# A change to a kernel

A Trainium2 kernel in raw Bass. Each change is traced through the code before it is run; then its result is given, and at the end why.

## The inputs

From the reference program:

~~~python
kernel_name = 'mk_hybrid_d1_jaxref_r8_71bbf6'
~~~

The reference program's inputs, by name, type and shape:

~~~text
L0_attn_a_in_features: float32 [8, 512, 128]
L0_attn_a_w_q: float32 [1024, 128]
L0_attn_a_w_k: float32 [1024, 128]
L0_attn_a_w_v: float32 [1024, 128]
L0_attn_a_w_o: float32 [128, 1024]
L0_attn_b_Wq: float32 [16, 128, 64]
L0_attn_b_Wk: float32 [16, 128, 64]
L0_attn_b_Wv: float32 [16, 128, 64]
L0_attn_b_Wo: float32 [1024, 128]
L0_attn_b_gamma: float32 [128]
L0_attn_b_beta: float32 [128]
L0_ffn_Win: float32 [128, 64]
L0_ffn_bin_: float32 [64]
L0_ffn_W1: float32 [64, 16]
L0_ffn_b1: float32 [64, 16]
L0_ffn_W2: float32 [64, 16]
L0_ffn_b2: float32 [64]
L0_ffn_Wout: float32 [64, 128]
L0_ffn_bout: float32 [128]
~~~

## The kernel

This version passes the check below. Parts that the changes do not touch are left out, as marked.

~~~python
from contextlib import ExitStack
import concourse.bass as bass
from concourse import mybir
F32 = mybir.dt.float32
F32R = mybir.dt.float32r
F16 = mybir.dt.float16
BF16 = mybir.dt.bfloat16
ALU = mybir.AluOpType
ACT = mybir.ActivationFunctionType
AX = mybir.AxisListType
P = 128
MASKED = -3.0e38
LN_EPS = 1e-5
LN_B_EPS = 1e-3
TINY = 1e-30
UNIT_ROWS = [(0, 1), (2,), (3,)]
NU = len(UNIT_ROWS)
SCORE_AT = {0: 0, 1: 256, 2: 0, 3: 0}
SCORE_N = {0: 256, 1: 256, 2: 384, 3: 512}
PAIR_AT = {0: 0, 1: 128, 2: 0, 3: 0}
def unit_blocks(u):
    return [(i, j) for i in UNIT_ROWS[u] for j in range(i + 1)]
def hybrid_kernel(nc, x_in, a_wq, a_wk, a_wv, a_wo, b_wq, b_wk, b_wv, b_wo, gamma, beta,
                  f_win, f_bin, f_w1, f_b1, f_w2, f_b2, f_wout, f_bout, out):
    B, S, D = x_in.shape
    H, _, E = b_wq.shape
    O = a_wq.shape[0]
    M, INNER = f_w1.shape
    QB = S // P
    NT = B * QB
    OC = O // P
    HP = H // 2
    PAIRS = B * HP
    J = INNER // 2
    SLOTS = 2 * HP
    assert D == P and S == 4 * P and 2 * E == P and 2 * M == P and H * E == O
    with ExitStack() as ctx:
        def sb(name, shape, dt=F32):
            return ctx.enter_context(nc.sbuf_tensor(name, shape, dt))
        sems = {}
        def sem(name):
            if name not in sems:
                sems[name] = ctx.enter_context(nc.semaphore(name))
            return sems[name]
        def wait(eng, name, count):
            if isinstance(count, int) and count <= 0:
                return
            eng.wait_ge(sem(name), count)
        wide = [ctx.enter_context(nc.psum_tensor(f"wide{i}", [P, 2, 512], F32)) for i in range(2)]
        bank = [wide[0][:, 0, :], wide[0][:, 1, :], wide[1][:, 0, :], wide[1][:, 1, :]]
        bank += [ctx.enter_context(nc.psum_tensor(f"bank{i}", [P, 512], F32))[:, :] for i in range(4, 8)]
# ... lines 52 to 59 left out
        beta_sb = sb("beta_sb", [P, P])
        bout_sb = sb("bout_sb", [P, P])
        win2 = sb("win2", [P, 2, M])
        wout2 = sb("wout2", [P, P])
# ... lines 64 to 71 left out
        vo_a = sb("vo_a", [P, P])
        wq_parts = sb("wq_parts", [P, HP, 2, P], F32R)
        wk_parts = sb("wk_parts", [P, HP, 2, P], F32R)
        wv_b_hi = sb("wv_b_hi", [P, O], F32R)
        wv_b_lo = sb("wv_b_lo", [P, O], F32R)
        wo_up = sb("wo_up", [P, HP, P])
        win_hi = sb("win_hi", [P, P], F32R)
        win_lo = sb("win_lo", [P, P], F32R)
# ... lines 80 to 93 left out
        def around_heads(name, shape, dt=F32):
            return around.enter_context(nc.sbuf_tensor(name, shape, dt))
# ... lines 96 to 107 left out
        q_sb = [sb(f"q_sb{k}", [P, S]) for k in range(2)]
        k_sb = [sb(f"k_sb{k}", [P, S]) for k in range(2)]
        ctx_sb = sb("ctx_sb", [P, QB, 2, E])
        ctx_t = sb("ctx_t", [P, S])
        ffn_s = sb("ffn_s", [P, S])
        ffn_g = sb("ffn_g", [P, S])
        def split_product(pe, dst, lhs_hi, lhs_lo, rhs_hi, rhs_lo, start=True, stop=True):
            pe.matmul(dst, lhs_hi, rhs_hi, start=start, stop=False)
            pe.matmul(dst, lhs_hi, rhs_lo, start=False, stop=False)
            return pe.matmul(dst, lhs_lo, rhs_hi, start=False, stop=stop)
        def scores(pe, dst, u, g_hi, g_lo, x_hi, x_lo, at):
            for i in UNIT_ROWS[u]:
                c, n = SCORE_AT[i], SCORE_N[i]
                split_product(pe, dst[:, c:c + n], g_hi[:, i * P:(i + 1) * P], g_lo[:, i * P:(i + 1) * P],
                              x_hi[:, bass.ds(at, n)], x_lo[:, bass.ds(at, n)], stop=False)
                last = pe.matmul(dst[:, c + i * P:c + (i + 1) * P], ident_bf[:, :], mask_bf[:, :],
                                 start=False, stop=True)
            return last
        def row_maxima(dve, src, u, neg_max):
            for i in UNIT_ROWS[u]:
                c = SCORE_AT[i]
                last = dve.tensor_reduce(neg_max[:, i:i + 1], src[:, c:c + (i + 1) * P], AX.X, ALU.max,
                                         negate=True)
            return last
        def exponentials(act, src, u, neg_max, sums):
            at = 0
            for i in UNIT_ROWS[u]:
                c, n = SCORE_AT[i], (i + 1) * P
                last = act.activation(prob[u][:, at:at + n], src[:, c:c + n], ACT.Exp,
                                      bias=neg_max[:, i:i + 1], accum_out=sums[:, i:i + 1])
                at += n
            return last
        def transposes(pe, dst, src, n):
            for k in range(n):
                last = pe.transpose(dst[:, k * P:(k + 1) * P], src[:, k * P:(k + 1) * P], ident[:, :])
            return last
        def weighted_values(pe, dst, u, v_hi, v_lo):
            k = 0
            for i, j in unit_blocks(u):
                blk = slice(k * P, (k + 1) * P)
                pe.matmul(dst(i), prob_t_hi[u][:, blk], v_hi(j), start=(j == 0), stop=False)
                pe.matmul(dst(i), prob_t_hi[u][:, blk], v_lo(j), start=False, stop=False)
                last = pe.matmul(dst(i), prob_t_lo[u][:, blk], v_hi(j), start=False, stop=(j == i))
                k += 1
            return last
        def prepare_loads_scalar(act):
            for k, (dst, src) in enumerate(a_loads):
                act.dma_start(dst, src).then_inc(sem(LOADED_QK_A if k < 2 else LOADED_A), 16)
        def prepare_loads_sync(sp):
            for dst, src in b_loads:
                sp.dma_start(dst, src).then_inc(sem(LOADED_B), 16)
            sp.wait_ge(sem("b2_zeroed"), 1)
            for dst, src in f_loads:
                sp.dma_start(dst, src).then_inc(sem(LOADED_F), 16)
        def prepare_gpsimd(pool):
            pool.memset(ident[:, :], 0.0).then_inc(sem("const_0"), 1)
# ... lines 164 to 242 left out
            def __init__(self, name, eps, applied=True):
                self.name, self.eps = name, eps
                self.stats = sb(f"{name}_stats", [P, QB, 6])
                self.mean_var = sb(f"{name}_mean_var", [P, QB, 2])
                self.neg_mean = sb(f"{name}_neg_mean", [P, QB])
                self.var_eps = sb(f"{name}_var_eps", [P, QB])
                self.rstd = sb(f"{name}_rstd", [P, QB])
                if applied:
                    self.y = sb(f"{name}_y", [P, QB, P])
                self.settle = sb(f"{name}_settle", [P, 2])
            def tokens(self):
                return self.y[:, :, :].rearrange("p a d -> p (a d)")
        def norm_statistics(dve, norm, src, n):
            for i in range(QB):
                last = dve.bn_stats(norm.stats[:, i, :], src(i))
            last.then_inc(sem(f"{norm.name}_st"), 1)
            wait(dve, f"{norm.name}_y", n)
            wait(dve, f"{norm.name}_st", n + 1)
            dve.memset(norm.settle[:, 0:1], 0.0)
            for i in range(QB):
                last = dve.bn_aggr(norm.mean_var[:, i, :], norm.stats[:, i, :])
            last.then_inc(sem(f"{norm.name}_mv"), 1)
        def norm_apply(pool, norm, src, n, free=()):
            name = norm.name
            wait(pool, f"{name}_mv", n + 1)
            pool.tensor_tensor(norm.neg_mean[:, :], norm.mean_var[:, :, 0], minus_one[:, :], ALU.mult)\
                .then_inc(sem(f"{name}_small"), 1)
            pool.tensor_tensor(norm.var_eps[:, :], norm.mean_var[:, :, 1], norm.eps[:, :], ALU.add)\
                .then_inc(sem(f"{name}_small"), 1)
            wait(pool, f"{name}_small", 3 * n + 2)
# ... lines 273 to 278 left out
            for i in range(QB):
                last = pool.tensor_scalar(norm.y[:, i, :], src(i), norm.neg_mean[:, i:i + 1], norm.rstd[:, i:i + 1],
                                          ALU.add, ALU.mult)
            last.then_inc(sem(f"{name}_y"), 1)
        ffn_norm = Norm("fn", ln_eps)
        ffn_xb = sb("ffn_xb", [P, 2 * QB, P])
        x_attn = sb("x_attn", [P, QB, P])
        x_ffn = sb("x_ffn", [P, QB, P])
        x_done = sb("x_done", [P, QB, P])
        def seq(b):
            return bass.ds(b * QB, QB)
        def ffn_project_pe(pe, bk, n, before=()):
            wait(pe, f"fn_y", n + 1)
            for s, c in before:
                wait(pe, s, c)
            transposes(pe, bk, ffn_norm.tokens(), QB)\
                .then_inc(sem("f_xt_ps"), 1)
        def ffn_s_pe(pe, bk, n):
            wait(pe, "f_xt_lo", n + 1)
            split_product(pe, bk[:, :], win_hi[:, :], win_lo[:, :], ffn_x_hi[:, :], ffn_x_lo[:, :])\
                .then_inc(sem("f_s_ps"), 1)
        def ffn_out_pe(pe, bk, n):
            wait(pe, "f_add", J * n + J)
            for i in range(QB):
                last = pe.matmul(bk[:, i * P:(i + 1) * P], ffn_g[:, i * P:(i + 1) * P], wout2[:, :],
                                 start=True, stop=True)
            last.then_inc(sem("f_o_ps"), 1)
        def ffn_xhi_act(act, bk, n):
            wait(act, "f_xt_ps", n + 1)
            wait(act, "f_s_ps", n)
            act.copy(ffn_x_hi[:, :], bk[:, :]).then_inc(sem("f_xt_hi"), 1)
        def ffn_xlo_dve(dve, bk, n):
            wait(dve, "f_xt_hi", n + 1)
            dve.tensor_tensor(ffn_x_lo[:, :], bk[:, :], ffn_x_hi[:, :].bitcast(F32), ALU.subtract)\
                .then_inc(sem("f_xt_lo"), 1)
        def ffn_s_act(act, bk, n):
            wait(act, "f_s_ps", n + 1)
            wait(act, "f_relu", J * n)
            act.activation(ffn_s[:, :], bk[:, :], ACT.Identity, bias=bin_2[:, 0:1]).then_inc(sem("f_s"), 1)
        def ffn_relu_act(act, n, j):
            if j == 0:
                wait(act, "f_s", n + 1)
            wait(act, "f_add", J * n + max(j - RELUS + 1, 0))
            act.activation(ffn_relu[:, j % RELUS, :], ffn_s[:, :], ACT.Relu, bias=b1_2[:, j:j + 1],
                           scale=w1_2[:, j:j + 1]).then_inc(sem("f_relu"), 1)
        def ffn_add_dve(dve, n, j):
            wait(dve, "f_relu", J * n + j + 1)
            if j == 0:
                wait(dve, "f_o_ps", n)
                dve.tensor_scalar(ffn_g[:, :], ffn_relu[:, 0, :], w2_2[:, 0:1], b2_2[:, 0:1], ALU.mult, ALU.add)\
                    .then_inc(sem("f_add"), 1)
            else:
                wait(dve, "f_add", J * n + j)
                dve.scalar_tensor_tensor(out=ffn_g[:, :], in0=ffn_relu[:, j % RELUS, :], scalar=w2_2[:, j:j + 1],
                                         in1=ffn_g[:, :], op0=ALU.mult, op1=ALU.add)\
                    .then_inc(sem("f_add"), 1)
        def ffn_xb_pool(pool, n, x_written):
            wait(pool, "f_x2", n - 1)
            wait(pool, *x_written)
            pool.tensor_tensor(ffn_xb[:, bass.ds(n % 2 * QB, QB), :], x_ffn[:, :, :], bout_sb[:, :].unsqueeze(1).broadcast_to([P, QB, P]), ALU.add)\
                .then_inc(sem("f_xb"), 1)
        def ffn_x_dve(dve, bk, n, free=()):
            wait(dve, "f_o_ps", n + 1)
            wait(dve, "f_xb", n + 1)
            wait(dve, "kept", 16 * n)
            for s, c in free:
                wait(dve, s, c)
            dve.tensor_tensor(x_done[:, :, :], bk[:, :].rearrange("p (a d) -> p a d", d=P), ffn_xb[:, bass.ds(n % 2 * QB, QB), :],
                              ALU.add)\
                .then_inc(sem("f_x2"), 1)
        at_norm = Norm("at", ln_eps)
# ... lines 350 to 354 left out
        SC, TR, GX, UO, FB = bank[0:3], bank[3:5], bank[5], bank[6], bank[7]
        def v_at(b):
            return b % 2 * S
        def holds(step, first, last):
            return not isinstance(step, int) or first <= step <= last
        def front_parts(b):
            return (holds(b, -2, B - 3), holds(b, -1, B - 2), holds(b, 0, B - 1), holds(b, 1, B),
                    holds(b, 2, B + 1), holds(b, 3, B + 2))
        def front_sync(sp, b):
            if holds(b, 0, B - 1):
                wait(sp, "at_x2", b)
                sp.dma_start(x_attn[:, :, :], x_tiles[:, seq(b), :]).then_inc(sem("x_in"), 16)
            if holds(b, 3, B + 2):
                wait(sp, "f_x2", b - 2)
                sp.dma_start(x_sb[:, seq(b - 3), :], x_done[:, :, :]).then_inc(sem("kept"), 16)
                sp.wait_ge(sem("consts"), 3)
                wait(sp, "bn_y", b - 2)
                sp.dma_start(y_res[:, seq(b - 3), :], b_norm.y[:, :, :]).then_inc(sem("y_res_in"), 16)
            if holds(b, -3, B - 4):
                wait(sp, "at_y", b + 3)
                sp.dma_start(x_next[:, :, :], x_tiles[:, seq(b + 3), :]).then_inc(sem("x_next_in"), 16)
        def front_tensor(pe, b):
            norm, attn_1, attn_2, ffn_1, ffn_2, turn = front_parts(b)
# ... lines 378 to 429 left out
            def relus(*js):
                if ffn_2:
                    for j in js:
                        ffn_relu_act(act, b - 2, j)
            def prob_t_scalar(u):
                if attn_2:
                    wait(act, "at_pt", NU * b + u + 1)
                    wait(act, "at_pv", NU * (b - 1) + u + 1)
                    w = len(unit_blocks(u)) * P
                    act.copy(prob_t_hi[u][:, 0:w], TR[u % 2][:, 0:w]).then_inc(sem("at_pt_hi"), 1)
# ... lines 440 to 473 left out
        def front_vector(dve, b):
            norm, attn_1, attn_2, ffn_1, ffn_2, turn = front_parts(b)
            def adds(*js):
                if ffn_2:
                    for j in js:
                        ffn_add_dve(dve, b - 2, j)
            def prob_t_vector(u):
                if attn_2:
                    wait(dve, "at_pt_hi", NU * b + u + 1)
                    w = len(unit_blocks(u)) * P
                    dve.tensor_tensor(prob_t_lo[u][:, 0:w], TR[u % 2][:, 0:w], prob_t_hi[u][:, 0:w], ALU.subtract)\
                        .then_inc(sem("at_pt_lo"), 1)
            for u in range(NU):
# ... lines 487 to 490 left out
                if u == 2 and turn:
                    ffn_x_dve(dve, FB, b - 3, free=[("bn_y", b - 3)])
                    wait(dve, "f_x2", b - 2)
                    norm_statistics(dve, b_norm, lambda i: x_done[:, i, :], b - 3)
            prob_t_vector(0)
            adds(3)
# ... lines 497 to 523 left out
            if attn_2:
# ... lines 525 to 533 left out
                for i in range(QB):
                    last = dve.scalar_tensor_tensor(out=x_ffn[:, i, :], in0=UO[:, i * P:(i + 1) * P],
                                                    scalar=at_scale[:, i:i + 1], in1=x_attn[:, i, :],
                                                    op0=ALU.mult, op1=ALU.add)
                last.then_inc(sem("at_x2"), 1)
                wait(dve, "at_x2", b + 1)
                norm_statistics(dve, ffn_norm, lambda i: x_ffn[:, i, :], b)
        def front_gpsimd(pool, b):
            norm, attn_1, attn_2, ffn_1, ffn_2, turn = front_parts(b)
            if ffn_1:
                ffn_xb_pool(pool, b - 1, ("at_x2", b))
            if turn:
                norm_apply(pool, b_norm, lambda i: x_done[:, i, :], b - 3, free=[("bn_xt_ps", b - 3), ("y_res_in", 16 * (b - 3))])
            if norm:
                norm_apply(pool, at_norm, lambda i: x_next[:, i, :], b + 2, free=[("at_xt_ps", b + 2)])
            if attn_2:
                norm_apply(pool, ffn_norm, lambda i: x_ffn[:, i, :], b, free=[("f_xt_ps", b)])
        NS = 2 * NU
        staging = ExitStack()
        def staged(name, shape):
            return staging.enter_context(nc.sbuf_tensor(name, shape, F32))
        wq_a = staged("wq_a", [P, OC, P])
        wk_a = staged("wk_a", [P, OC, P])
        wv_a = staged("wv_a", [P, OC, P])
        wo_a = staged("wo_a", [P, O])
        wq_b = staged("wq_b", [P, H, E])
        wk_b = staged("wk_b", [P, H, E])
        wv_b = staged("wv_b", [P, H, E])
        wo_b = staged("wo_b", [P, HP, P])
        wo_a_t = staged("wo_a_t", [P, OC, P])
        staging.close()
        LOADED_QK_A, LOADED_A, LOADED_B, LOADED_F = "load_qk_a", "load_a", "load_b", "load_f"
        a_loads = [(wq_a[:, :, :], a_wq.rearrange("(c p) i -> p c i", p=P)),
                   (wk_a[:, :, :], a_wk.rearrange("(c p) i -> p c i", p=P)),
                   (wo_a[:, :], a_wo),
                   (wv_a[:, :, :], a_wv.rearrange("(c p) i -> p c i", p=P))]
        b_loads = [(wq_b[:, :, :], b_wq.rearrange("h d e -> d h e")),
                   (wk_b[:, :, :], b_wk.rearrange("h d e -> d h e")),
                   (wv_b[:, :, :], b_wv.rearrange("h d e -> d h e")),
                   (wo_b[:, :, :], b_wo.rearrange("(c p) d -> p c d", p=P))]
        f_loads = [(win2[:, 0, :], f_win), (win2[:, 1, :], f_win),
                   (wout2[0:M, :], f_wout), (wout2[M:P, :], f_wout),
                   (w1_2[0:M, :], f_w1[:, 0:J]), (w1_2[M:P, :], f_w1[:, J:INNER]),
                   (b1_2[0:M, :], f_b1[:, 0:J]), (b1_2[M:P, :], f_b1[:, J:INNER]),
                   (w2_2[0:M, :], f_w2[:, 0:J]), (w2_2[M:P, :], f_w2[:, J:INNER]),
                   (bin_2[0:M, :], f_bin.rearrange("(m o) -> m o", o=1)),
                   (bin_2[M:P, :], f_bin.rearrange("(m o) -> m o", o=1)),
                   (b2_2[0:M, :], f_b2.rearrange("(m o) -> m o", o=1)),
                   (gamma_sb[:, :], gamma.rearrange("(o d) -> o d", o=1).broadcast_to([P, P])),
                   (beta_sb[:, :], beta.rearrange("(o d) -> o d", o=1).broadcast_to([P, P])),
                   (bout_sb[:, :], f_bout.rearrange("(o d) -> o d", o=1).broadcast_to([P, P]))]
        x_tiles = x_in.rearrange("b (n p) d -> p (b n) d", p=P)
        out_tiles = out.rearrange("b (n p) d -> p (b n) d", p=P)
        ALL_B, ALL_F = 16 * len(b_loads), 16 * len(f_loads)
        v_hi = sb("v_hi", [P, SLOTS * QB * P], F16)
        v_lo = sb("v_lo", [P, SLOTS * QB * P], F16)
        RELUS = 4
        ffn_relu = v_hi[:, 0:2 * RELUS * S].bitcast(F32).rearrange("p (r t) -> p r t", t=S)
        neg_max = [sb(f"neg_max{k}", [P, 2, QB]) for k in range(2)]
        sums = [sb(f"sums{k}", [P, 2, QB]) for k in range(2)]
        rsum = [sb(f"rsum{k}", [P, 2, QB]) for k in range(2)]
        QK, CT, MB, YA = bank[4], bank[5], bank[6], bank[7]
        VB = [MB, CT, YA, bank[0]]
        VSLICES = 2 * QB
        LAG = 4
        DRAIN = HP + 4
        relu_two = sb("relu_two", [P, 2, S])
        ffn_xt = x_attn[:, :, :].rearrange("p a d -> p (a d)")
        x_beta, y_gb = at_norm.y, b_norm.y
        y_norm = Norm("yn", ln_b_eps, applied=False)
        def pair_exists(b, p):
            return 0 <= HP * b + p < PAIRS
        def earlier(b, p, n):
            return (b, p - n) if p >= n else (b - 1, p - n + HP)
        def later(b, p):
            return (b, p + 1) if p + 1 < HP else (b + 1, 0)
        def number(b, p):
            return b * HP + p
        def unit_width(u):
            return len(unit_blocks(u)) * P
        def score_banks(p, u):
            return wide[(NU * p + u) % 2]
        def v_slot_at(b, p):
            return (b % 2 * HP + p) * (QB * P)
        def v_dst(buf, b, k):
            whole = buf[:, :].rearrange("p (s r) -> p s r", r=QB * P)
            slot = b % 2 * HP + k % 2 * (HP // 2)
            return whole[:, bass.ds(slot, HP // 2), bass.ds(k // 2 * P, P)]
        def first_values_tensor(pe, k):
            wait(pe, "v_lo", k - len(VB) + 1)
            x = slice(k // 2 * P, (k // 2 + 1) * P)
            half = slice(k % 2 * 512, (k % 2 + 1) * 512)
            split_product(pe, VB[k % len(VB)], xt_hi[:, x], xt_lo[:, x], wv_b_hi[:, half], wv_b_lo[:, half])\
                .then_inc(sem("v_ps"), 1)
        def values_tensor(pe, b, p):
            n = number(b, p)
            if n < 2:
                wait(pe, "v_lo", n + VSLICES)
            wait(pe, "ctx_t", n - 1)
            x = slice((b + 1) * S + p // 2 * P, (b + 1) * S + (p // 2 + 1) * P)
            half = slice(p % 2 * 512, (p % 2 + 1) * 512)
            split_product(pe, MB, xt_hi[:, x], xt_lo[:, x], wv_b_hi[:, half], wv_b_lo[:, half])\
                .then_inc(sem("v_ps"), 1)
        def values_scalar(act, b, k, bk):
            wait(act, "v_ps", number(b, k) + 1)
            act.copy(v_dst(v_hi, b, k), bk[:, :].rearrange("p (s c) -> p s c", c=P)).then_inc(sem("v_hi"), 1)
        def values_vector(dve, b, k, bk):
            wait(dve, "v_hi", number(b, k) + 1)
            dve.tensor_tensor(v_dst(v_lo, b, k), bk[:, :].rearrange("p (s c) -> p s c", c=P), v_dst(v_hi, b, k),
                              ALU.subtract).then_inc(sem("v_lo"), 1)
        def project_tensor(pe, b, p, parts, done):
            n = number(b, p)
            wait(pe, *(("k_sb", n) if done == "q_ps" else ("q_sb", n + 1)))
            if done == "q_ps" and p == 4:
                wait(pe, "g_done", b - 1)
            if done == "q_ps" and p == 7:
                wait(pe, "g_xt", b)
            if done == "q_ps" and p == 0:
                wait(pe, "g_s", b - 1)
            at = bass.ds(b * S, S)
            split_product(pe, QK, parts[:, p, 0, :], parts[:, p, 1, :], xt_hi[:, at], xt_lo[:, at])\
                .then_inc(sem(done), 1)
        def queries_scalar(act, b, p):
            n = number(b, p)
            wait(act, "q_ps", n + 1)
            wait(act, "s2", n - 1)
            act.activation(q_sb[p % 2][:, :], QK, ACT.Copy, scale=float(E) ** -0.5).then_inc(sem("q_sb"), 1)
        def keys_scalar(act, b, p):
            n = number(b, p)
            wait(act, "k_ps", n + 1)
            wait(act, "s2", n - 1)
            act.copy(k_sb[p % 2][:, :], QK).then_inc(sem("k_sb"), 1)
        def pair_scores(pe, b, p, u):
            n = number(b, p)
            if u == 0:
                wait(pe, "q_sb", n + 1)
                wait(pe, "k_sb", n + 1)
            if u == 2:
                wait(pe, "p0", n + 1)
            else:
                wait(pe, f"p{u + 1}", n)
            dst = score_banks(p, u)
            q, k = q_sb[p % 2], k_sb[p % 2]
            for i in UNIT_ROWS[u]:
                c, m = PAIR_AT[i], (i + 1) * P
                for h in range(2):
                    e = slice(h * E, (h + 1) * E)
                    pe.matmul(dst[:, h, c:c + m], q[e, i * P:(i + 1) * P], k[e, 0:m], start=(i == UNIT_ROWS[u][0]),
                              stop=False)
            for i in UNIT_ROWS[u]:
                c = PAIR_AT[i] + i * P
                for h in range(2):
                    last = pe.matmul(dst[:, h, c:c + P], ident_bf[:, :], mask_bf[:, :], start=False,
                                     stop=(i == UNIT_ROWS[u][-1]))
            last.then_inc(sem(f"s{u}"), 1)
        def pair_values(pe, b, p, u):
            n = number(b, p)
            if u == 0:
                wait(pe, "ctx", n)
            if u == 0 and p == 0:
                wait(pe, "v_lo", (b + 1) * VSLICES)
            wait(pe, f"pt_hi{u}", 16 * (n + 1))
            wait(pe, f"pt{u}", 16 * (n + 1))
            at = v_slot_at(b, p)
            m = len(unit_blocks(u))
            for h in range(2):
                for k, (i, j) in enumerate(unit_blocks(u)):
                    dst = CT[:, i * P + h * E:i * P + (h + 1) * E]
                    hi = v_hi[:, bass.ds(at + (j * P + h * E), E)]
                    lo = v_lo[:, bass.ds(at + (j * P + h * E), E)]
                    pe.matmul(dst, prob_t[u][:, h * m + k, :], hi, start=(j == 0), stop=False)
                    pe.matmul(dst, prob_t[u][:, h * m + k, :], lo, start=False, stop=False)
                    last = pe.matmul(dst, prob_t[u][:, (2 + h) * m + k, :], hi, start=False, stop=(j == i))
            last.then_inc(sem(f"pv{u}"), 1)
        def context_turn_tensor(pe, b, p):
            n = number(b, p)
            wait(pe, "ctx", n + 1)
            wait(pe, "v_lo", min(n + 2 + VSLICES, PAIRS))
            transposes(pe, MB, ctx_sb[:, :, :, :].rearrange("p a h e -> p (a h e)"), QB).then_inc(sem("ctx_t_ps"), 1)
        def output_tensor(pe, b, p):
            n = number(b, p)
            wait(pe, "ctx_t", n + 1)
            if p == 0:
                wait(pe, "y_acc", b)
            for i in range(QB):
                last = pe.matmul(YA[:, i * P:(i + 1) * P], ctx_t[:, i * P:(i + 1) * P], wo_up[:, p, :],
                                 start=(p == 0 and i == 0), stop=(p == HP - 1 and i == QB - 1))
            last.then_inc(sem("y_ps"), 1)
        def heads_tensor(pe, b, p):
            fresh = pair_exists(b, p)
            for s in range(NU):
                if fresh:
                    pair_scores(pe, b, p, s)
                old = earlier(b, p, 2 if s < LAG - NU else 1)
                if pair_exists(*old):
                    pair_values(pe, *old, (s - LAG) % NU)
                if s == 0:
                    if pair_exists(*later(b, p)):
                        project_tensor(pe, *later(b, p), wq_parts, "q_ps")
                    if pair_exists(*earlier(b, p, 3)):
                        output_tensor(pe, *earlier(b, p, 3))
                if s == 1:
                    if pair_exists(*later(b, p)):
                        project_tensor(pe, *later(b, p), wk_parts, "k_ps")
                    if pair_exists(*earlier(b, p, 2)):
                        context_turn_tensor(pe, *earlier(b, p, 2))
                if s == 2 and p == 5 and 0 <= b - 1 < B:
                    back_turn_tensor(pe, b - 1)
                if s == 2 and p == 6 and 0 <= b - 1 < B:
                    back_s_tensor(pe, b - 1)
                if s == 2 and p == 2 and 0 <= b - 2 < B:
                    back_out_tensor(pe, b - 2)
                if s == 2 and b < B - 1:
                    values_tensor(pe, b, p)
        def heads_scalar(act, b, p):
            n = number(b, p)
            for s in range(NU):
                if s == 2 and p == 5 and 0 <= b - 1 < B:
                    back_xt_scalar(act, b - 1)
                if s == 2 and p == 6 and 0 <= b - 1 < B:
                    back_s_scalar(act, b - 1)
                if pair_exists(b, p):
                    wait(act, f"m{s}", n + 1)
                    wait(act, f"pl{s}", n)
                    if s == 0:
                        wait(act, "rsum", n - 1)
                    at = 0
                    for h in range(2):
                        for i in UNIT_ROWS[s]:
                            c, m = PAIR_AT[i], (i + 1) * P
                            last = act.activation(prob_2[s][:, at:at + m], score_banks(p, s)[:, h, c:c + m], ACT.Exp,
                                                  bias=neg_max[p % 2][:, h, i:i + 1],
                                                  accum_out=sums[p % 2][:, h, i:i + 1])
                            at += m
                    last.then_inc(sem(f"p{s}"), 1)
                if s == 0 and pair_exists(*later(b, p)):
                    queries_scalar(act, *later(b, p))
                if s == 1 and pair_exists(*later(b, p)):
                    keys_scalar(act, *later(b, p))
                if s == 1 and pair_exists(*earlier(b, p, 2)):
                    wait(act, "ctx_t_ps", n - 1)
                    wait(act, "y_ps", n - 2)
                    act.copy(ctx_t[:, :], MB[:, :]).then_inc(sem("ctx_t"), 1)
                if s == 2 and b < B - 1:
                    values_scalar(act, b + 1, p, MB)
                if p == 7 and 0 <= b - 1 < B:
                    back_relu_scalar(act, b - 1, s)
                if p < 2 and NU + p * NU + s < J and 0 <= b - 2 < B:
                    back_relu_scalar(act, b - 2, NU + p * NU + s)
        def split_vector(dve, b, p, u):
            n = number(b, p)
            w = 2 * unit_width(u)
            wait(dve, f"p{u}", n + 1)
            wait(dve, f"pt_hi{u}", 16 * n)
            wait(dve, f"pt{u}", 16 * n)
            dve.tensor_copy(prob_hl[u][:, 0:w], prob_2[u][:, 0:w]).then_inc(sem(f"ph{u}"), 1)
        def heads_vector(dve, b, p):
            n = number(b, p)
            before = earlier(b, p, 1)
            for s in range(NU):
                if pair_exists(b, p):
                    wait(dve, f"s{s}", n + 1)
                    if s == 0:
                        wait(dve, "p2", n - 1)
                    for i in UNIT_ROWS[s]:
                        c, m = PAIR_AT[i], (i + 1) * P
                        last = dve.tensor_reduce(neg_max[p % 2][:, :, i:i + 1], score_banks(p, s)[:, :, c:c + m], AX.X,
                                                 ALU.max, negate=True)
                    last.then_inc(sem(f"m{s}"), 1)
                u = (s - 1) % NU
                if pair_exists(*(before if s == 0 else (b, p))):
                    split_vector(dve, *(before if s == 0 else (b, p)), u)
                if s == 0 and pair_exists(*before):
                    wait(dve, "p2", n)
                    wait(dve, "ctx", n - 2)
                    dve.reciprocal(rsum[(p + 1) % 2][:, :, :], sums[(p + 1) % 2][:, :, :]).then_inc(sem("rsum"), 1)
                if s == 0 and pair_exists(*earlier(b, p, 2)):
                    wait(dve, "pv2", n - 1)
                    wait(dve, "rsum", n - 1)
                    wait(dve, "ctx_t_ps", n - 2)
                    dve.tensor_tensor(ctx_sb[:, :, :, :], CT[:, :].rearrange("p (a h e) -> p a h e", h=2, e=E),
                                      rsum[p % 2][:, :, :].rearrange("p h a -> p a h").unsqueeze(3)
                                      .broadcast_to([P, QB, 2, E]), ALU.mult).then_inc(sem("ctx"), 1)
                if s == 0:
                    bv, pv = before
                    if 0 <= bv < B - 1:
                        values_vector(dve, bv + 1, pv, MB)
                if s == 1 and p == 2 and 0 <= b - 1 < B:
                    back_sum_vector(dve, b - 1)
                if s == 2 and p == 2 and 0 <= b - 2 < B:
                    back_done_vector(dve, b - 2)
                if s == 2 and p == 2 and 0 <= b - 1 < B:
                    wait(dve, "y_acc", b)
                    back_statistics(dve, y_norm, lambda i: y_res[:, (b - 1) * QB + i, :], "gy", b - 1)
                if s == 1 and p == 3 and 0 <= b - 1 < B:
                    back_center_vector(dve, b - 1)
                if s == 2 and p == 3 and 0 <= b - 1 < B:
                    back_residual_vector(dve, b - 1)
                if s == 1 and p == 4 and 0 <= b - 1 < B:
                    wait(dve, "g_x", b)
                    back_statistics(dve, ffn_norm, lambda i: x_ffn[:, i, :], "gf", b - 1)
                if p == 7 and s > 0 and 0 <= b - 1 < B:
                    back_add_vector(dve, b - 1, s - 1)
                if p < 2 and 0 <= b - 2 < B:
                    back_add_vector(dve, b - 2, 2 + p * NU + s)
        def heads_gpsimd(pool, b, p):
            n = number(b, p)
            if pair_exists(b, p):
                for u in range(NU):
                    w = 2 * unit_width(u)
                    wait(pool, f"ph{u}", n + 1)
                    pool.tensor_tensor(prob_hl[u][:, w:2 * w], prob_2[u][:, 0:w], prob_hl[u][:, 0:w], ALU.subtract)\
                        .then_inc(sem(f"pl{u}"), 1)
                    back_gpsimd(pool, b, p, u)
            else:
                for u in range(NU):
                    back_gpsimd(pool, b, p, u)
        def heads_sync(sp, b, p):
            n = number(b, p)
            if pair_exists(b, p):
                for u in range(NU):
                    m = 2 * len(unit_blocks(u))
                    sp.wait_ge(sem("wo_up"), 1)
                    wait(sp, f"ph{u}", n + 1)
                    wait(sp, f"pv{u}", n)
                    sp.dma_start_transpose(prob_t[u][:, 0:m, :], prob_hl[u][:, 0:m * P]).then_inc(sem(f"pt_hi{u}"), 16)
                    sp.wait_ge(sem("wo_up"), 1)
                    wait(sp, f"pl{u}", n + 1)
                    sp.dma_start_transpose(prob_t[u][:, m:2 * m, :], prob_hl[u][:, m * P:2 * m * P])\
                        .then_inc(sem(f"pt{u}"), 16)
            if p == 3 and 0 <= b - 2 < B:
                wait(sp, "g_done", b - 1)
                sp.dma_start(out_tiles[:, seq(b - 2), :], x_done[:, :, :]).then_inc(sem("stored"), 16)
        def back_sum_vector(dve, c):
            wait(dve, "y_ps", HP * (c + 1))
            wait(dve, "y_res_in", 16 * B)
            tokens = y_res[:, seq(c), :]
            dve.tensor_tensor(tokens, YA[:, :].rearrange("p (a d) -> p a d", d=P), tokens, ALU.add)\
                .then_inc(sem("y_acc"), 1)
        def back_statistics(dve, norm, src, done, c):
            for i in range(QB):
                last = dve.bn_stats(norm.stats[:, i, :], src(i))
            last.then_inc(sem(f"{done}_st"), 1)
            wait(dve, f"{done}_st", c + 1)
            for i in range(QB):
                last = dve.bn_aggr(norm.mean_var[:, i, :], norm.stats[:, i, :])
            last.then_inc(sem(f"{done}_mv"), 1)
        def back_rstd_gpsimd(pool, norm, done, c):
            wait(pool, f"{done}_mv", c + 1)
            pool.tensor_tensor(norm.var_eps[:, :], norm.mean_var[:, :, 1], norm.eps[:, :], ALU.add)\
                .then_inc(sem(f"{done}_ve"), 1)
            wait(pool, f"{done}_ve", c + 1)
            pool.tensor_tensor(norm.rstd[:, :], norm.var_eps[:, :], rs_power[:, :], ALU.pow)\
                .then_inc(sem(f"{done}_rstd"), 1)
        def back_center_vector(dve, c):
            wait(dve, "gy_mv", c + 1)
            for i in range(QB):
                last = dve.scalar_tensor_tensor(out=y_gb[:, i, :], in0=y_res[:, c * QB + i, :],
                                                scalar=y_norm.mean_var[:, i, 0:1], in1=gamma_sb[:, :],
                                                op0=ALU.subtract, op1=ALU.mult)
            last.then_inc(sem("g_c"), 1)
        def back_residual_vector(dve, c):
            wait(dve, "g_c", c + 1)
            wait(dve, "gy_rstd", c + 1)
            wait(dve, "x_beta", c + 1)
            wait(dve, "g_xb", c)
            for i in range(QB):
                last = dve.scalar_tensor_tensor(out=x_ffn[:, i, :], in0=y_gb[:, i, :],
                                                scalar=y_norm.rstd[:, i:i + 1], in1=x_beta[:, i, :],
                                                op0=ALU.mult, op1=ALU.add)
            last.then_inc(sem("g_x"), 1)
        def back_add_vector(dve, c, j):
            wait(dve, "g_relu", J * c + j + 1)
            if j == 0:
                wait(dve, "g_o_ps", c)
                dve.tensor_scalar(ffn_g[:, :], relu_two[:, 0, :], w2_2[:, 0:1], b2_2[:, 0:1], ALU.mult, ALU.add)\
                    .then_inc(sem("g_add"), 1)
            else:
                wait(dve, "g_add", J * c + j)
                dve.scalar_tensor_tensor(out=ffn_g[:, :], in0=relu_two[:, j % 2, :], scalar=w2_2[:, j:j + 1],
                                         in1=ffn_g[:, :], op0=ALU.mult, op1=ALU.add).then_inc(sem("g_add"), 1)
        def back_done_vector(dve, c):
            wait(dve, "g_o_ps", c + 1)
            wait(dve, "g_xb", c + 1)
            wait(dve, "kept", 16 * B)
            wait(dve, "stored", 16 * c)
            dve.tensor_tensor(x_done[:, :, :], QK[:, :].rearrange("p (a d) -> p a d", d=P), ffn_xb[:, 0:QB, :],
                              ALU.add).then_inc(sem("g_done"), 1)
        def back_gpsimd(pool, b, p, u):
            c = b - 1
            if not 0 <= c < B:
                return
            if p == 2 and u == 1:
                wait(pool, "kept", 16 * B)
                wait(pool, "g_x", c)
                pool.tensor_tensor(x_beta[:, :, :], x_sb[:, seq(c), :],
                                   beta_sb[:, :].unsqueeze(1).broadcast_to([P, QB, P]), ALU.add)\
                    .then_inc(sem("x_beta"), 1)
            if p == 3 and u == 0:
                back_rstd_gpsimd(pool, y_norm, "gy", c)
            if p == 4 and u == 1:
                back_rstd_gpsimd(pool, ffn_norm, "gf", c)
                pool.tensor_tensor(ffn_norm.neg_mean[:, :], ffn_norm.mean_var[:, :, 0], minus_one[:, :], ALU.mult)\
                    .then_inc(sem("gf_nm"), 1)
            if p == 5 and u == 0:
                wait(pool, "gf_rstd", c + 1)
                wait(pool, "gf_nm", c + 1)
                wait(pool, "g_xt_ps", c)
                for i in range(QB):
                    last = pool.tensor_scalar(ffn_norm.y[:, i, :], x_ffn[:, i, :], ffn_norm.neg_mean[:, i:i + 1],
                                              ffn_norm.rstd[:, i:i + 1], ALU.add, ALU.mult)
                last.then_inc(sem("g_y"), 1)
            if p == 4 and u == 2:
                wait(pool, "g_x", c + 1)
                wait(pool, "g_done", c)
                pool.tensor_tensor(ffn_xb[:, 0:QB, :], x_ffn[:, :, :],
                                   bout_sb[:, :].unsqueeze(1).broadcast_to([P, QB, P]), ALU.add)\
                    .then_inc(sem("g_xb"), 1)
        def bank_left(b, p):
            return min(number(b, p) + 2, PAIRS)
        def back_turn_tensor(pe, c):
            wait(pe, "g_y", c + 1)
            wait(pe, "g_done", c)
            wait(pe, "k_sb", bank_left(c + 1, 5))
            transposes(pe, QK, ffn_norm.tokens(), QB).then_inc(sem("g_xt_ps"), 1)
        def back_s_tensor(pe, c):
            wait(pe, "g_xt", c + 1)
            wait(pe, "k_sb", bank_left(c + 1, 6))
            pe.matmul(QK[:, :], win2[:, :, :].rearrange("p a m -> p (a m)"), ffn_xt, start=True, stop=True)\
                .then_inc(sem("g_s_ps"), 1)
        def back_out_tensor(pe, c):
            wait(pe, "g_add", J * c + J)
            wait(pe, "k_sb", bank_left(c + 2, 2))
            for i in range(QB):
                last = pe.matmul(QK[:, i * P:(i + 1) * P], ffn_g[:, i * P:(i + 1) * P], wout2[:, :],
                                 start=True, stop=True)
            last.then_inc(sem("g_o_ps"), 1)
        def back_xt_scalar(act, c):
            wait(act, "g_xt_ps", c + 1)
            wait(act, "g_s_ps", c)
            act.copy(ffn_xt, QK[:, :]).then_inc(sem("g_xt"), 1)
        def back_s_scalar(act, c):
            wait(act, "g_s_ps", c + 1)
            wait(act, "g_relu", J * c)
            act.activation(ffn_s[:, :], QK[:, :], ACT.Identity, bias=bin_2[:, 0:1]).then_inc(sem("g_s"), 1)
        def back_relu_scalar(act, c, j):
            wait(act, "g_s", c + 1)
            wait(act, "g_add", J * c + j - 1)
            act.activation(relu_two[:, j % 2, :], ffn_s[:, :], ACT.Relu, bias=b1_2[:, j:j + 1],
                           scale=w1_2[:, j:j + 1]).then_inc(sem("g_relu"), 1)
        block = ctx.enter_context(nc.Block())
        def over_steps(eng, body, first, loop, last):
            for b in range(first, loop[0]):
                body(eng, b)
            with eng.Fori(*loop) as b:
                body(eng, b)
            for b in range(loop[1], last + 1):
                body(eng, b)
        def over_front(eng, body):
            over_steps(eng, body, -1, (4, B - 2), B + 2)
        def over_pairs(eng, body):
            for b in range(B):
                for p in range(HP):
                    body(eng, b, p)
            for d in range(DRAIN):
                body(eng, B + d // HP, d % HP)
        @block.sync
        def _(sp):
            front_sync(sp, -3)
            prepare_loads_sync(sp)
            over_steps(sp, front_sync, -2, (3, B - 3), B + 2)
            over_pairs(sp, heads_sync)
            sp.wait_ge(sem("stored"), 16 * B)
        @block.gpsimd
        def _(pool):
            prepare_gpsimd(pool)
            pool.wait_ge(sem(LOADED_F), ALL_F)
            over_front(pool, front_gpsimd)
            over_pairs(pool, heads_gpsimd)
        @block.tensor
        def _(pe):
            prepare_tensor(pe)
            pe.wait_ge(sem("qk_a_lo"), 1)
            pe.wait_ge(sem("vo_a"), 1)
            pe.wait_ge(sem("win_lo"), 1)
            over_front(pe, front_tensor)
# ... lines 1020 to 1023 left out
            for k in range(VSLICES):
                first_values_tensor(pe, k)
            project_tensor(pe, 0, 0, wq_parts, "q_ps")
            project_tensor(pe, 0, 0, wk_parts, "k_ps")
            pe.wait_ge(sem("v_lo"), VSLICES)
            over_pairs(pe, heads_tensor)
        @block.scalar
        def _(act):
            prepare_loads_scalar(act)
            prepare_scalar(act)
            over_front(act, front_scalar)
            for k in range(VSLICES):
                values_scalar(act, 0, k, VB[k % len(VB)])
            queries_scalar(act, 0, 0)
            keys_scalar(act, 0, 0)
            over_pairs(act, heads_scalar)
        @block.vector
        def _(dve):
            front_vector(dve, -2)
            prepare_vector(dve)
            over_front(dve, front_vector)
            for k in range(VSLICES):
                values_vector(dve, 0, k, VB[k % len(VB)])
            over_pairs(dve, heads_vector)
_INS = ['L0_attn_a_in_features', 'L0_attn_a_w_q', 'L0_attn_a_w_k', 'L0_attn_a_w_v', 'L0_attn_a_w_o',
# ... lines 1049 to 1051 left out
def kernel(**inputs):
# ... lines 1053 to 1057 left out
    for name in _INS:
        a = np.ascontiguousarray(inputs[name])
        arrays[f"in_{name}"] = a
        args.append(nc.dram_tensor(f"in_{name}", a.shape, mybir.dt.from_np(a.dtype), kind="ExternalInput").ap())
    shape = inputs[_INS[0]].shape
    args.append(nc.dram_tensor("out_x", shape, F32, kind="ExternalOutput").ap())
# ... lines 1064 to 1067 left out
~~~

## The check

Each version is built for the chip and then run in the instruction-level simulator with its race detector on. The run must end, and the outputs must be finite and agree with the reference within bounds. A version can fail by a data race, a semaphore race, a deadlock, NaN or inf, wrong values, a read of memory that it has not written, or a refusal by the build. The simulator fills memory that was never written with NaN and refuses most reads of bytes that still belong to an earlier tile.

## Change 1, to the kernel above

~~~diff
--- before.py
+++ after.py
@@ -596,7 +596,8 @@
         VB = [MB, CT, YA, bank[0]]
         VSLICES = 2 * QB
         LAG = 4
-        DRAIN = HP + 4
+        DRAIN = 2 * HP + 1
+        RELU_PAIRS = (0, 1, 5, 6)
         relu_two = sb("relu_two", [P, 2, S])
         ffn_xt = x_attn[:, :, :].rearrange("p a d -> p (a d)")
         x_beta, y_gb = at_norm.y, b_norm.y
@@ -644,12 +645,12 @@
         def project_tensor(pe, b, p, parts, done):
             n = number(b, p)
             wait(pe, *(("k_sb", n) if done == "q_ps" else ("q_sb", n + 1)))
-            if done == "q_ps" and p == 4:
-                wait(pe, "g_done", b - 1)
             if done == "q_ps" and p == 7:
                 wait(pe, "g_xt", b)
             if done == "q_ps" and p == 0:
                 wait(pe, "g_s", b - 1)
+            if done == "q_ps" and p == 1:
+                wait(pe, "g_done", b - 2)
             at = bass.ds(b * S, S)
             split_product(pe, QK, parts[:, p, 0, :], parts[:, p, 1, :], xt_hi[:, at], xt_lo[:, at])\
                 .then_inc(sem(done), 1)
@@ -741,7 +742,7 @@
                     back_turn_tensor(pe, b - 1)
                 if s == 2 and p == 6 and 0 <= b - 1 < B:
                     back_s_tensor(pe, b - 1)
-                if s == 2 and p == 2 and 0 <= b - 2 < B:
+                if s == 2 and p == 7 and 0 <= b - 2 < B:
                     back_out_tensor(pe, b - 2)
                 if s == 2 and b < B - 1:
                     values_tensor(pe, b, p)
@@ -776,10 +777,8 @@
                     act.copy(ctx_t[:, :], MB[:, :]).then_inc(sem("ctx_t"), 1)
                 if s == 2 and b < B - 1:
                     values_scalar(act, b + 1, p, MB)
-                if p == 7 and 0 <= b - 1 < B:
-                    back_relu_scalar(act, b - 1, s)
-                if p < 2 and NU + p * NU + s < J and 0 <= b - 2 < B:
-                    back_relu_scalar(act, b - 2, NU + p * NU + s)
+                if p in RELU_PAIRS and s < 2 and 0 <= b - 2 < B:
+                    back_relu_scalar(act, b - 2, 2 * RELU_PAIRS.index(p) + s)
         def split_vector(dve, b, p, u):
             n = number(b, p)
             w = 2 * unit_width(u)
@@ -820,22 +819,20 @@
                         values_vector(dve, bv + 1, pv, MB)
                 if s == 1 and p == 2 and 0 <= b - 1 < B:
                     back_sum_vector(dve, b - 1)
-                if s == 2 and p == 2 and 0 <= b - 2 < B:
-                    back_done_vector(dve, b - 2)
                 if s == 2 and p == 2 and 0 <= b - 1 < B:
                     wait(dve, "y_acc", b)
                     back_statistics(dve, y_norm, lambda i: y_res[:, (b - 1) * QB + i, :], "gy", b - 1)
                 if s == 1 and p == 3 and 0 <= b - 1 < B:
                     back_center_vector(dve, b - 1)
-                if s == 2 and p == 3 and 0 <= b - 1 < B:
+                if s == 0 and p == 4 and 0 <= b - 1 < B:
                     back_residual_vector(dve, b - 1)
-                if s == 1 and p == 4 and 0 <= b - 1 < B:
+                if s == 2 and p == 4 and 0 <= b - 1 < B:
                     wait(dve, "g_x", b)
                     back_statistics(dve, ffn_norm, lambda i: x_ffn[:, i, :], "gf", b - 1)
-                if p == 7 and s > 0 and 0 <= b - 1 < B:
-                    back_add_vector(dve, b - 1, s - 1)
-                if p < 2 and 0 <= b - 2 < B:
-                    back_add_vector(dve, b - 2, 2 + p * NU + s)
+                if p in RELU_PAIRS and s > 0 and 0 <= b - 2 < B:
+                    back_add_vector(dve, b - 2, 2 * RELU_PAIRS.index(p) + s - 1)
+                if s == 2 and p == 7 and 0 <= b - 2 < B:
+                    back_done_vector(dve, b - 2)
         def heads_gpsimd(pool, b, p):
             n = number(b, p)
             if pair_exists(b, p):
@@ -861,9 +858,9 @@
                     wait(sp, f"pl{u}", n + 1)
                     sp.dma_start_transpose(prob_t[u][:, m:2 * m, :], prob_hl[u][:, m * P:2 * m * P])\
                         .then_inc(sem(f"pt{u}"), 16)
-            if p == 3 and 0 <= b - 2 < B:
-                wait(sp, "g_done", b - 1)
-                sp.dma_start(out_tiles[:, seq(b - 2), :], x_done[:, :, :]).then_inc(sem("stored"), 16)
+            if p == 0 and 0 <= b - 3 < B:
+                wait(sp, "g_done", b - 2)
+                sp.dma_start(out_tiles[:, seq(b - 3), :], x_done[:, :, :]).then_inc(sem("stored"), 16)
         def back_sum_vector(dve, c):
             wait(dve, "y_ps", HP * (c + 1))
             wait(dve, "y_res_in", 16 * B)
@@ -917,7 +914,8 @@
             wait(dve, "g_xb", c + 1)
             wait(dve, "kept", 16 * B)
             wait(dve, "stored", 16 * c)
-            dve.tensor_tensor(x_done[:, :, :], QK[:, :].rearrange("p (a d) -> p a d", d=P), ffn_xb[:, 0:QB, :],
+            dve.tensor_tensor(x_done[:, :, :], QK[:, :].rearrange("p (a d) -> p a d", d=P),
+                              ffn_xb[:, c % 2 * QB:(c % 2 + 1) * QB, :],
                               ALU.add).then_inc(sem("g_done"), 1)
         def back_gpsimd(pool, b, p, u):
             c = b - 1
@@ -932,6 +930,12 @@
             if p == 3 and u == 0:
                 back_rstd_gpsimd(pool, y_norm, "gy", c)
             if p == 4 and u == 1:
+                wait(pool, "g_x", c + 1)
+                wait(pool, "g_done", c - 1)
+                pool.tensor_tensor(ffn_xb[:, c % 2 * QB:(c % 2 + 1) * QB, :], x_ffn[:, :, :],
+                                   bout_sb[:, :].unsqueeze(1).broadcast_to([P, QB, P]), ALU.add)\
+                    .then_inc(sem("g_xb"), 1)
+            if p == 4 and u == 2:
                 back_rstd_gpsimd(pool, ffn_norm, "gf", c)
                 pool.tensor_tensor(ffn_norm.neg_mean[:, :], ffn_norm.mean_var[:, :, 0], minus_one[:, :], ALU.mult)\
                     .then_inc(sem("gf_nm"), 1)
@@ -943,17 +947,11 @@
                     last = pool.tensor_scalar(ffn_norm.y[:, i, :], x_ffn[:, i, :], ffn_norm.neg_mean[:, i:i + 1],
                                               ffn_norm.rstd[:, i:i + 1], ALU.add, ALU.mult)
                 last.then_inc(sem("g_y"), 1)
-            if p == 4 and u == 2:
-                wait(pool, "g_x", c + 1)
-                wait(pool, "g_done", c)
-                pool.tensor_tensor(ffn_xb[:, 0:QB, :], x_ffn[:, :, :],
-                                   bout_sb[:, :].unsqueeze(1).broadcast_to([P, QB, P]), ALU.add)\
-                    .then_inc(sem("g_xb"), 1)
         def bank_left(b, p):
             return min(number(b, p) + 2, PAIRS)
         def back_turn_tensor(pe, c):
             wait(pe, "g_y", c + 1)
-            wait(pe, "g_done", c)
+            wait(pe, "g_done", c - 1)
             wait(pe, "k_sb", bank_left(c + 1, 5))
             transposes(pe, QK, ffn_norm.tokens(), QB).then_inc(sem("g_xt_ps"), 1)
         def back_s_tensor(pe, c):
@@ -963,7 +961,8 @@
                 .then_inc(sem("g_s_ps"), 1)
         def back_out_tensor(pe, c):
             wait(pe, "g_add", J * c + J)
-            wait(pe, "k_sb", bank_left(c + 2, 2))
+            wait(pe, "g_s", min(c + 2, B))
+            wait(pe, "k_sb", bank_left(c + 2, 7))
             for i in range(QB):
                 last = pe.matmul(QK[:, i * P:(i + 1) * P], ffn_g[:, i * P:(i + 1) * P], wout2[:, :],
                                  start=True, stop=True)
~~~

### Trace

1. The diff in order.
- `DRAIN` goes from HP+4 to 2*HP+1, and `RELU_PAIRS = (0, 1, 5, 6)` is new.
- `project_tensor`: the `g_done` wait moves from p==4 (count b-1) to p==1 (count b-2). Bank QK.
- `heads_tensor`: `back_out_tensor(b-2)` moves from p 2 to p 7.
- `heads_scalar`: the relus of c=b-2 sit at four pairs, s<2. `relu_two`, `g_relu`.
- `heads_vector`: residual to (p4,s0), ffn statistics to (p4,s2), adds to s>0 of the four pairs, done to (p7,s2).
- `heads_sync`: the store of b-3 goes to p 0. `x_done`, `stored`.
- `back_done_vector` and the pool's xb use slot c%2 of `ffn_xb`; xb goes to (p4,u1), rstd and neg_mean to (p4,u2). The xb wait becomes `g_done` c-1.
- `back_turn_tensor` waits `g_done` c-1. `back_out_tensor` gains `g_s` min(c+2,B) and uses bank_left(c+2,7).

2. Sizes. Slices of 512 with `p % 2` and 8 VSLICES give O=1024, H=16, HP=8. The old schedule adds j=0..1 and 2..7, so J=8. The new relus have j = 2*index+s = 0..7 and the new adds 2*index+s-1 = 0..7. Each j occurs once, in order.

3. Does the drain reach all work? d runs 0..16: (B,0..7), (B+1,0..7), (B+2,0). c=B-1: out and done at (B+1,7), store at (B+2,0), where b-3=B-1<B and `g_done` B is reachable. The final `stored` 16*B is met. At (B+2,0), b-2=B shuts off relus and adds.

4. `relu_two` with two slots. Relu j waits `g_add` 8c+j-1, so add j-2 has read that slot. For j=0 the count 8c-1 covers add 6 of c-1, the last reader of slot 0; for j=1 the count 8c covers add 7. Timing at b=c+2: relu 2 at (1,s0) needs add 0 from DVE (0,s1); relu 3 needs add 1 from (0,s2); relu 6 at (6,s0) needs add 4 from (5,s1); relu 7 at (6,s1) needs add 5 from (5,s2). All are earlier.

5. `ffn_s`. `back_s_scalar(c+1)` is at (c+2,6,s2), with `g_relu` 8(c+1). Relu 7 of c is issued at (c+2,6,s1), earlier on the same queue, so the count is reachable and no live value is overwritten. Relus of c wait `g_s` c+1, set at (c+1,6).

6. `ffn_g`. Add 0 of c at (c+2,0,s1) waits `g_o_ps` c; out of c-1 is issued at (c+1,7,s2). Out of c waits `g_add` 8c+8, with add 7 at (c+2,6,s2). This holds.

7. QK in a steady block b=c+2. Step (b,6): q and k of pair 7, then the S product at s2. Step (b,7): q of (b+1,0) waits `g_s` (b+1)-1 = b = c+2, right for back c+1; then k, then out(c). Out waits k_sb = number(b,7)+2, which `keys_scalar` reaches at (b,7,s1). The next QK write is q of (b+1,1), issued at (b+1,0,s0), with `wait(pe, "g_done", b - 2)` = b-1 = c+1. Done(c) is exactly that count. First trips: (2,1) waits 0 and is skipped; (3,1) waits 1, after done(0) at (2,7).

8. QK in the drain, where no projection stands between. Turn(B-1) at (B,5) waits `g_done` B-2, which done(B-3) supplied at (B-1,7). S(B-1) at (B,6) waits `g_xt` B. Out(B-2) at (B,7) waits `g_s` min(B,B)=B, so the scalar read has ended. Out(B-1) at (B+1,7) has no `g_done` wait: can it write QK while done(B-2) reads? It waits `g_add` 8B, incremented by a DVE add issued after done(B-2). The Trainium skill on VectorE says that the queue is strict FIFO and that the next op, unless unheld, starts after the pipe empties; the unheld exception needs a closer look.

9. Under that exception an op may start a little earlier, but eight adds follow done(B-2), each with `wait(dve, "g_add", J * c + j)` on the one before, and each streams a full 512 columns. The program also gets its multi-instruction completions from the last one, as in `last.then_inc(sem(f"m{s}"), 1)`, which covers earlier reductions that read the same PSUM. Done(B-2) is therefore finished when `g_add` reaches 8B, in the order that this kernel's own signals use.

10. `ffn_xb`. xb(c) is written at (c+1,4,u1) in slot c%2 after `g_done` c-1, which is done(c-2), the last reader of that slot. Done(c) at (c+2,7) waits `g_xb` c+1; xb(c+1) has meanwhile gone to the other slot. The tile has 2*QB rows, so slice 4:8 is in bounds. Front readers of slot 1 are behind: pool waited `kept` 16*B at (.,2,u1).

11. `x_ffn`. Residual(c) waits `g_xb` c for xb(c-1), but y(c-1) at (c,5,u0) reads it too. Residual also waits `x_beta` c+1, incremented by pool at (c+1,2,u1), after y(c-1) in pool order on the same partitions. The same wait protects `mean_var` against pool's reads at (c,4,u2). xb(c) waits `g_x` c+1, from DVE (c+1,4,s0).

12. Does moving xb ahead of rstd make a cycle? Pool (b,4,u1) follows ph1 from DVE (b,4,s2), after the residual. Pool (b,4,u2) needs ph2 from DVE (b,5,s0) and `gf_mv` from (b,4,s2). Pool (b,5,u0) needs ph0 from DVE (b,5,s1), then makes y. PE turn at (b,5,s2) waits `g_y`; those DVE steps need only PE work from s0 and s1 of that pair. ACT (b,5,s2) starts with `g_xt_ps`, while k_sb came from its s1. Residual needs `gy_rstd` (pool 3,u0) and `x_beta` (pool 2,u1), both earlier. No cycle.

13. Done at DVE (b,7,s2) waits for out at PE (b,7,s2). Before out, PE needs pt1 of pair (b,6), k_sb from ACT (b,7,s1), `g_s` from ACT (b,6,s2) and adds already issued: nothing from DVE after done. PE (b+1,0,s0) then waits `g_done`, and ACT's relu 0 follows q; DVE's add 0 comes only at s1. This closes.

14. `x_done` and stores. Store(c-1) is at (c+2,0) after `g_done` c; done(c) at (c+2,7) waits `stored` 16c. Store(c) waits `g_done` c+1, so only one store is in flight on `stored` and no count can be filled by two DMAs. SP waits after its own transposes of (b,0), on DVE (b-1,7), whose transposes were already issued. A plain DMA beside transposes from one stream needs no further guard.

15. No new operand type appears; DVE still reads one PSUM input in done, and pool touches SBUF only. The omitted lines of `front_tensor`, `front_scalar` and `front_vector` are unchanged, and nothing above rests on them.

16. Weighing: every moved access has a covering count, and each drain step has its producer. The riskiest new access is out(B-1) overwriting QK after done(B-2), with only `wait(pe, "g_add", J * c + J)` and DVE order behind it; that line closes it. The forecast is a pass.

Verdict before the run: it passes the check (chance of passing: 88 in 100).

### Result

The version passed the check. It also gave the right result on a Trainium2 chip.

## Why change 1 passed

A near version failed with a data race:

~~~text
PsumBankConflict: PSUM bank conflict (core 0): PE WRITE(bank4) and the earlier Activation READ(bank4) both use PSUM bank 4, partitions 0-31, and nothing orders them: the earlier instruction is Activation instruction #1026 and engine PE is only synchronized with Activation instructions through #1025.
Prior Instruction I-12814 : ACT Activation wait:S[g_relu]>=56 out=[dt.float32@ffn_s_set:[[512, 128], [1, 512]]] in=[dt.float32@bank4_set:[[512, 128], [1, 512]], dt.float32@bin_2_set:[[1, 128], [1, 1]], 1, 0] func=ActivationFunctionType.Identity  update:S[g_s]++1
[cut]
~~~

From that version to this one:

~~~diff
--- before.py
+++ after.py
@@ -952,4 +952,5 @@
         def back_turn_tensor(pe, c):
             wait(pe, "g_y", c + 1)
+            wait(pe, "g_done", c - 1)
             wait(pe, "k_sb", bank_left(c + 1, 5))
             transposes(pe, QK, ffn_norm.tokens(), QB).then_inc(sem("g_xt_ps"), 1)
@@ -961,4 +962,5 @@
         def back_out_tensor(pe, c):
             wait(pe, "g_add", J * c + J)
+            wait(pe, "g_s", min(c + 2, B))
             wait(pe, "k_sb", bank_left(c + 2, 7))
             for i in range(QB):
~~~

The weak place is QK, which is `bank[4]`, in the drain. While a next block exists, the query projection of its pair 0 waits `wait(pe, "g_s", b - 1)`, so `back_out_tensor` follows the ScalarE read of QK on the PE queue. After the last block no projection is issued, and `wait(pe, "k_sb", bank_left(c + 2, 7))` is capped at PAIRS, already met. The protection is `wait(pe, "g_s", min(c + 2, B))`.

The near version lacks that line. It also lacks the `g_done` wait in `back_turn_tensor`, which is placed before the matmul that feeds this ScalarE read and so cannot order a PE write after it. Its message names the earlier access: the Identity activation that reads bank4 under `S[g_relu]>=56`, which is `back_s_scalar` with c=7, as J is 8. The PE write is not named. It is likely `back_out_tensor` with c=6, with B=8, since a later block would bring back the projection's wait. That matmul's `g_add` count of 56 follows relu 7 of c=6, the scalar instruction issued just before in the drain. This fits PE being synchronized through #1025 and not #1026. With the line, c=6 waits for `g_s` 8.

The rule comes from the message, and the Trainium skill's PSUM page agrees: TensorE and ScalarE may not use one bank and quadrant at once. It says that the chip raises a collision error there (near version on a chip: not run).

The trace in hindsight. The forecast was right. Step 8 decided it: it took the drain apart from the steady blocks and closed out(B-2) with "waits `g_s` min(B,B)=B", the line whose absence the near version's message exposes. Step 7's count for the steady blocks, `g_s` c+2, also recounts correctly.

Step 9 is false in "eight adds follow done(B-2), each with `wait(dve, "g_add", J * c + j)` on the one before": add 0 takes the `j == 0` branch, which waits on `g_relu` and `g_o_ps`, so seven adds carry that wait. The ordering still stands: the `g_add` count that PE waits for is reached by a DVE add issued after done(B-2).

Step 16 ranked out(B-1) after done(B-2) as riskiest, while the near version broke on the `g_s` side. The passing run settles the checker's view of that doubt, and the correct chip run found no fault there.

To carry over. When work on a shared PSUM bank moves into a drain, list the waits that it inherited from instructions issued only while pairs exist, and check that the moved instruction is still ordered after the bank's last reader on another engine. Check also whether a capped count, such as one limited by `min(..., PAIRS)`, is already met by then.
